# A change to a kernel

A Trainium2 kernel in raw Bass. Each change is traced through the code before it is run; then its result is given, and at the end why.

## The inputs

From the reference program:

~~~python
kernel_name = 'mk_xattn_ffn_d2_seqx_r4_bee8a3'
~~~

The reference program's inputs, by name, type and shape:

~~~text
x: float32 [16, 256, 256]
ctx_1024: float32 [16, 77, 256]
L0_ffn_gate_w: float32 [16, 256]
L0_ffn_gate_b: float32 [16]
L0_ffn_We1: float32 [16, 256, 128]
L0_ffn_be1: float32 [16, 128]
L0_ffn_We2: float32 [16, 128, 256]
L0_ffn_be2: float32 [16, 256]
L0_ffn_We3: float32 [16, 256, 128]
L0_ffn_be3: float32 [16, 128]
L0_ffn_ws1: float32 [256, 256]
L0_ffn_bs1: float32 [256]
L0_ffn_ws2: float32 [256, 256]
L0_ffn_bs2: float32 [256]
L0_ffn_ws3: float32 [256, 256]
L0_ffn_bs3: float32 [256]
L1_xattn_w_sim: float32 [768]
L1_xattn_b_sim: float32 [1]
L1_xattn_W_qv: float32 [1024, 256]
L1_xattn_b_qv: float32 [256]
L1_ffn_centroids: float32 [8, 256]
L1_ffn_ln_g: float32 [8, 256]
L1_ffn_ln_b: float32 [8, 256]
L1_ffn_w1: float32 [8, 1024, 256]
L1_ffn_b1: float32 [8, 1024]
L1_ffn_w2: float32 [8, 256, 1024]
L1_ffn_b2: float32 [8, 256]
~~~

## The kernel

This version passes the check below. Parts that the changes do not touch are left out, as marked.

~~~python
from contextlib import ExitStack
import numpy as np
import concourse.bass as bass
from concourse import mybir
ALU = mybir.AluOpType
ACT = mybir.ActivationFunctionType
AX = mybir.AxisListType
F32 = mybir.dt.float32
I32 = mybir.dt.int32
U32 = mybir.dt.uint32
P = 128
B, S, D = 16, 256, 256
C = 77
TOK = B * S
NT = TOK // P
TPB = S // P
KD = D // P
EPS = 1e-5
# ... lines 19 to 27 left out
C_ID, C_TRI, C_ONE, C_IOTA = 0, 128, 256, 384
# ... lines 29 to 38 left out
def flat3(ap):
    return ap.rearrange("p a k n -> p (a k) n")
def flat2(ap):
    return ap.rearrange("p a n -> p (a n)")
# ... lines 43 to 48 left out
U1 = 2
# ... lines 50 to 63 left out
        chain(dve.tensor_tensor(r["mask"], ohs[0], ohs[1], ALU.add))
# ... lines 65 to 81 left out
    for oh, slot in zip(ohs, slots):
# ... lines 83 to 89 left out
class Chain:
    def __init__(self, eng, sem, base=0):
        self.eng, self.sem, self.base, self.n = eng, sem, base, 0
    def __call__(self, ins):
        self.n += 1
        ins.then_inc(self.sem, 1)
        self.eng.wait_ge(self.sem, self.base + self.n)
# ... lines 97 to 99 left out
def build(nc, top, a, out):
    def sb(ctx, name, shape, dt=F32):
        return ctx.enter_context(nc.sbuf_tensor(name, shape, dt))
    def pb(ctx, name, shape, dt=F32):
        return ctx.enter_context(nc.psum_tensor(name, shape, dt))
    def sem(name):
        return top.enter_context(nc.semaphore(name))
    cst = sb(top, "cst", [P, C_WIDE])
    ident = cst[:, C_ID:C_ID + P]
    xres = sb(top, "xres", [P, NT, D])
    ctx_all = sb(top, "ctx_sb", [P, B, D])
    ctx_sb = ctx_all[0:C, :, :]
    mv = sb(top, "mv", [P, NT, 2])
    rstd = sb(top, "rstd", [P, NT])
    nmr = sb(top, "nmr", [P, NT])
    st6 = sb(top, "st6", [P, NT, 6])
    lnt = sb(top, "lnt", [P, 3, NT])
    rows = [sb(top, f"rows{g}", [P, 4, D]) for g in range(2)]
# ... lines 118 to 141 left out
    def norm_tile(dve, dst, t):
        return dve.tensor_scalar(dst, flat2(xres[:, bass.ds(t, 1), :]), rstd[:, bass.ds(t, 1)], nmr[:, bass.ds(t, 1)],
                                 ALU.mult, ALU.add)
    def rstd_steps(dve, chain, s_var, s_root):
        ve, t0, t1 = lnt[:, 0, :], lnt[:, 1, :], lnt[:, 2, :]
# ... lines 147 to 154 left out
    xs0 = nc.dram_tensor("xs0", [NTL0 * P, D], F32).ap()
    ys0 = nc.dram_tensor("ys0", [NTL0 * P, D], F32).ap()
    xs1 = nc.dram_tensor("xs1", [NTL1 * P, D], F32).ap()
    ys1 = nc.dram_tensor("ys1", [NTL1 * P, D], F32).ap()
# ... lines 159 to 161 left out
        for rows in (xs0, xs1):
# ... lines 163 to 177 left out
def phase_warp(nc, a, out_tok, k):
    sb, pb, sem = k["sb"], k["pb"], k["warp_sem"]
    cst, ident, xres, rstd, nmr, lnt, st6 = (k[n] for n in ("cst", "ident", "xres", "rstd", "nmr", "lnt", "st6"))
    x_tok, s_cst = k["x_tok"], k["s_cst"]
    with ExitStack() as ctx:
        ctx_sb = k["ctx_sb"]
        DSK = RPL * STEPS * WCOL
        RSK = (RPL + 1) * SKEW
        CH = (LANES - 1) * RPL * S
        arena = sb(ctx, "w_arena", [P, max(DSK + RSK, CH)])
# ... lines 188 to 203 left out
        xn = [k["rows"][u][:, 0:TPB, :] for u in range(2)]
        xT = [sb(ctx, f"w_xT{u}", [P, KD, S]) for u in range(2)]
# ... lines 206 to 222 left out
        s_ln, s_xnp, s_tp, s_xT, s_sq, s_dd, s_d2 = (sem("w_" + n) for n in ("ln", "xn", "tp", "xT", "sq", "dd", "d2"))
# ... lines 224 to 229 left out
        s_corner, s_st2 = k["sem"]("w_corner"), sem("w_st2")
# ... lines 231 to 286 left out
        def _(act):
# ... lines 288 to 295 left out
            def root(b, u, fresh=False):
# ... lines 297 to 312 left out
        def _(pe):
            pe.wait_ge(s_cst, 16)
            pe.wait_ge(c_in, 16)
            def turn(b, u, fresh=False):
                if not fresh:
                    pe.wait_ge(s_cTs, b - 1)
                pe.wait_ge(s_ctp, b + 1)
                for i in range(TPB):
                    for kb in range(KD):
                        ins = pe.transpose(tpx[u][:, kb, i * P:(i + 1) * P], xn[u][:, i, kb * P:(kb + 1) * P], ident)
                ins.then_inc(s_tp, 1)
                for kb in range(KD):
                    ins = pe.transpose(tpc[u][:, kb, 0:C], path[u][:, kb * P:(kb + 1) * P], ident[0:C, 0:C])
                ins.then_inc(s_cT, 1)
# ... lines 327 to 367 left out
        def _(dve):
# ... lines 369 to 376 left out
            def fetch(b, u):
                for i in range(TPB):
                    k["norm_tile"](dve, xn[u][:, i, :], b * TPB + i)
                dve.tensor_copy(path[u][:, :], flat2(ctx_sb[:, bass.ds(b, 1), :])).then_inc(s_ctp, 1)
            def turned(b, u):
                dve.wait_ge(s_tp, b + 1)
                dve.tensor_copy(xT[u][:, :, :], tpx[u][:, :, :]).then_inc(s_xT, 1)
                dve.wait_ge(s_cT, b + 1)
                dve.tensor_copy(cT[u][:, :, :], tpc[u][:, :, 0:C]).then_inc(s_cTs, 1)
# ... lines 386 to 414 left out
            mask = [max(q - 1, 0) for q in range(32)]
# ... lines 416 to 463 left out
            def stats(b):
                for i in range(TPB):
                    t = b * TPB + i
                    dve.bn_stats(flat2(st6[:, bass.ds(t, 1), :]), flat2(xres[:, bass.ds(t, 1), :])).then_inc(s_st2, 1)
# ... lines 468 to 482 left out
def phase_moe0(nc, a, out_tok, k):
    sb, pb, sem = k["sb"], k["pb"], k["sem"]
    cst, ident, xres, rstd, nmr, lnt = (k[n] for n in ("cst", "ident", "xres", "rstd", "nmr", "lnt"))
    xs, ys, rows, slots, wk = (k[n] for n in ("xs0", "ys0", "rows", "slots", "wk"))
    NE, G4 = E0, E0 // GRP
    NG = TOK // 512
    with ExitStack() as ctx:
        w13 = sb(ctx, "e_w13", [P, KD, NE, 2 * I0])
        w2 = sb(ctx, "e_w2", [P, NE, D])
        b13 = sb(ctx, "e_b13", [P, NE, 2 * I0])
        b2 = sb(ctx, "e_b2", [P, NE, D])
        ws1 = sb(ctx, "e_ws1", [P, KD, 2 * I0])
        ws3 = sb(ctx, "e_ws3", [P, KD, 2 * I0])
        ws2 = sb(ctx, "e_ws2", [P, KD, D])
        bs13 = sb(ctx, "e_bs13", [P, 2, KD])
        bs2 = sb(ctx, "e_bs2", [P, D])
        gw = sb(ctx, "e_gw", [P, KD, NE])
        gb = sb(ctx, "e_gb", [P, NE])
        xT = sb(ctx, "e_xT", [P, NG, KD * 512])
        xT4 = xT[:, :, :].rearrange("p g (k n) -> p g k n", k=KD)
        EARLY = 3
        xn = [rows[0][:, u, :] for u in range(4)]
# ... lines 505 to 511 stand in the diff
        xinT = [v.rearrange("p u (k n) -> p u k n", k=KD) for v in expert_buf(0, 1024)]
        yo, hb, sg, gT = expert_buf(2048, 1024), expert_buf(4096, 1024), expert_buf(6144, 512), expert_buf(7168, 512)
        big = [arena[:, 512 * i:512 * i + 512].rearrange("p (t e) -> p t e", e=NE) for i in range(6)]
        sr, scb, oh1, oh2, t3, mask = big[0], big[1], big[2], big[3], big[4], big[5]
        small = sb(ctx, "e_small", [P, 8, NT * G4])
# ... lines 517 to 519 left out
        r = {"totE": sr.rearrange("p t e -> p (t e)").rearrange("p (e t) -> p e t", e=NE), "t3": t3, "mask": mask,
             "cum": scb.rearrange("p t e -> p (t e)").rearrange("p (e t) -> p e t", e=NE), "sst": sb(ctx, "e_sst", [P, NE + 1])[:, :],
             "ti": sb(ctx, "e_ti", [P, NE], I32)[:, :], "red": small[:, 2, 0:NT],
             "cmp": arena[0:1, 0:NTL0 * NE].rearrange("p (t e) -> p t e", e=NE), "tsum": sb(ctx, "e_tsum", [1, NTL0])[:, :]}
        for i, n in enumerate(("cnt", "tl", "tend", "delta")):
            r[n] = small[:, 3 + i, 0:NE]
        bank = [pb(ctx, f"e_bank{u}", [P, 512]) for u in range(8)]
        w_in = [sem(f"e_w_in{i}") for i in range(5)]
        (s_st, s_var, s_root, s_dve, s_xn, s_tp, s_xT, s_xTall, s_gs, s_gate, s_exp, s_max, s_mask, s_rank, s_slot) = (
            sem("e_" + n) for n in ("st", "var", "root", "dve", "xn_s", "tp", "xT_s", "xTall", "gs", "gate", "exp", "max",
                                    "mask", "rank", "slot"))
        s_h1, s_si, s_h3, s_gsh, s_zp, s_z, s_row = (sem("e_" + n) for n in ("h1", "si", "h3", "gsh_s", "zp", "z", "row"))
        sct = [sem(f"e_sct{u}") for u in range(4)]
        x_in = [sem(f"e_x_in{g}") for g in range(2)]
        y_out = [sem(f"e_y_out{g}") for g in range(2)]
        s_xt, s_xe, s_hh, s_hb, s_sg, s_g, s_gt, s_ge, s_yp, s_yo = (
            sem("e_" + n) for n in ("xt", "xe", "hh", "hb_s", "sg_s", "g", "gt", "ge", "yp", "yo_s"))
        s_c0, s_gpool = sem("e_c0"), sem("e_gpool")
        NH = NTL0 // (2 * U0)
# ... lines 539 to 544 left out
        def _(sp):
            for old in k["old_sems"]:
                sp.sem_clear(old)
            sp.dma_start(gw[:, :, :], a["gate_w"]).then_inc(w_in[0], 16)
# ... lines 549 to 563 left out
            def load(h, g):
                sp.dma_start(rows[g][:, :, :], tiles(xs, h, g)).then_inc(x_in[g], 16)
# ... lines 566 to 568 left out
            def store(h, g):
                sp.wait_ge(s_yo, first(h, g) + U0)
                sp.dma_start(tiles(ys, h, g), yo[g]).then_inc(y_out[g], 16)
# ... lines 572 to 582 left out
            store(NH - 1, 0)
            store(NH - 1, 1)
            for g in range(2):
                sp.wait_ge(y_out[g], 16 * NH)
        @block.gpsimd
        def _(pool):
            with pool.Fori(0, EARLY) as g:
# ... lines 590 to 593 left out
            for t in range(NT):
                pool.wait_ge(s_row, t + 1)
                for i in range(K0):
                    pool.indirect_dma_start(out=xs, out_offset=bass.IndirectOffsetOnAxis(ap=slots[i][:, t:t + 1], axis=0),
                                            in_=xn[t % 4], in_offset=None).then_inc(sct[t % 4], 16)
        @block.scalar
# ... lines 600 to 610 stand in the diff
            with act.Fori(0, NG) as g:
                for i in range(KD):
                    act.wait_ge(s_h1, g * 4 + 2 * i + 1)
                    act.activation(ssh[i], bank[2 * i][:, :], ACT.Silu, bias=bs13[:, 0, i:i + 1]).then_inc(s_si, 1)
                    act.wait_ge(s_h1, g * 4 + 2 * i + 2)
                    act.activation(gsh[i], bank[2 * i + 1][:, :], ACT.Identity, bias=bs13[:, 1, i:i + 1]).then_inc(s_si, 1)
                for q in range(2):
                    act.wait_ge(s_zp, g * 2 + q + 1)
                    act.copy(flat2(xT[:, bass.ds(g, 1), q * 512:(q + 1) * 512]), bank[4 + q][:, :]).then_inc(s_z, 1)
            def turned_in(h, g):
                for u in range(U0):
                    act.wait_ge(s_xt, first(h, g) + u + 1)
                    act.copy(xinT[g][:, u, :, :], bank[4 * g + u][:, 0:D].rearrange("p (k n) -> p k n", k=KD)).then_inc(s_xe, 1)
# ... lines 624 to 627 left out
            def turned_gated(h, g):
                for u in range(U0):
                    act.wait_ge(s_gt, first(h, g) + u + 1)
                    act.copy(gT[g][:, u, :], bank[4 * g + u][:, 0:P]).then_inc(s_ge, 1)
# ... lines 632 to 636 left out
            silu(0, 0)
            half(0, 1, 0, 0)
            with act.Fori(1, NH) as h:
                half(h, 0, h - 1, 1)
                half(h, 1, h, 0)
            turned_gated(NH - 1, 1)
# ... lines 643 to 662 stand in the diff
                        for kb in range(KD):
                            ins = pe.matmul(bank[2 * i + j][:, :], w[:, kb, i * P:(i + 1) * P],
                                            flat2(flat2b(xT4[:, bass.ds(g, 1), kb:kb + 1, :])), start=(kb == 0), stop=(kb == KD - 1))
                        ins.then_inc(s_h1, 1)
                for q in range(4):
                    if q == 0 and not fresh:
                        pe.wait_ge(s_z, g * 2)
                    for i in range(KD):
                        pe.wait_ge(s_gated, (g_gated * 2) + i + 1)
                        ins = pe.matmul(bank[4 + q // 2][:, (q % 2) * D:(q % 2 + 1) * D], gsh[i][:, q * P:(q + 1) * P], ws2[:, i, :],
# ... lines 673 to 676 left out
            with pe.Fori(1, EARLY - 1) as g:
# ... lines 678 to 680 left out
            pe.matmul(bank[7][:, :], cst[:, C_ONE:C_ONE + P], mask.rearrange("p t e -> p (t e)"), start=True, stop=True).then_inc(s_rank, 1)
# ... lines 682 to 685 left out
            pe.wait_ge(s_z, 2 * NG)
            pe.wait_ge(s_slot, 1)
            pe.wait_ge(s_c0, 2 * NG)
# ... lines 689 to 703 left out
            def turn_gated(h, g):
                for u in range(U0):
                    pe.wait_ge(s_g, first(h, g) + u + 1)
                    pe.transpose(bank[4 * g + u][:, 0:P], sg[g][:, u, :], ident).then_inc(s_gt, 1)
            def out_rows(h, g, es):
                for u in range(U0):
                    pe.wait_ge(s_ge, first(h, g) + u + 1)
                    pe.matmul(bank[4 * g + u][:, D:2 * D], gT[g][:, u, :], flat2(w2[:, bass.ds(es[u], 1), :]), start=True, stop=True).then_inc(s_yp, 1)
# ... lines 712 to 722 left out
            with pe.Fori(1, NH) as h:
                es = half(h, 0, h - 1, 1)
                half(h, 1, h, 0, es)
            turn_gated(NH - 1, 1)
            out_rows(NH - 1, 1, experts(pe, NH - 1, 1))
        @block.vector
        def _(dve):
            chain = Chain(dve, s_dve)
# ... lines 731 to 747 stand in the diff
            dve.tensor_tensor(sr, sr, wide(mx), ALU.subtract).then_inc(s_max, 1)
            dve.wait_ge(s_exp, 1)
            chain(dve.tensor_reduce(mx, scb, AX.X, ALU.add))
            chain(dve.reciprocal(t1, mx))
            chain(dve.tensor_tensor(sr, scb, wide(t1), ALU.mult))
            chain(dve.tensor_tensor(scb, sr, gb[:, :].unsqueeze(1).to_broadcast([P, NT, NE]), ALU.add))
            v4 = scb.rearrange("p t (g e) -> p (t g) e", e=GRP)
            hi1, lo1, hi2, lo2, gs, gt = (small[:, i, :] for i in range(6))
# ... lines 756 to 759 left out
            chain(dve.tensor_tensor(gs, hi1, hi2, ALU.max))
# ... lines 761 to 763 left out
            chain(dve.tensor_tensor(gs, gs, gt, ALU.add))
# ... lines 765 to 786 left out
            def row(t):
                if t >= 4:
                    dve.wait_ge(sct[t % 4], 16 * K0 * (t // 4))
                k["norm_tile"](dve, xn[t % 4], t).then_inc(s_row, 1)
# ... lines 791 to 815 left out
            def biased(h, g, es):
                for u in range(U0):
                    dve.wait_ge(s_hh, first(h, g) + u + 1)
                    dve.tensor_tensor(hb[g][:, u, :], bank[4 * g + u][:, D:2 * D], flat2(b13[:, bass.ds(es[u], 1), :]), ALU.add).then_inc(s_hb, 1)
# ... lines 820 to 823 left out
            def results(h, g, es, fresh=False):
                if not fresh:
                    dve.wait_ge(y_out[g], h * 16)
                for u in range(U0):
                    dve.wait_ge(s_yp, first(h, g) + u + 1)
                    dve.tensor_tensor(yo[g][:, u, :], bank[4 * g + u][:, D:2 * D], flat2(b2[:, bass.ds(es[u], 1), :]), ALU.add).then_inc(s_yo, 1)
# ... lines 830 to 845 left out
def phase_xattn(nc, a, out_tok, k):
    sb, sem = k["sb"], k["sem"]
    pb = k["pb"]
    cst, ident, xres, st6, rows, slots, wk = (k[n] for n in ("cst", "ident", "xres", "st6", "rows", "slots", "wk"))
    ones = cst[:, C_ONE:C_ONE + P]
    TPP = 2 * TPB
    with ExitStack() as ctx:
# ... lines 853 to 866 left out
        gmx, erow, esum, battn, tmp = two("gmx", [1, 1]), two("erow", [1, S]), two("esum", [1, 2]), two("battn", [P, TPB]), two("tmp", [P, TPB, D])
        xn, hcT, hqT, prT, wp = (four(n, s) for n, s in (("xn", [P, TPB, D]), ("hcT", [P, KD, S]), ("hqT", [P, KD, S]),
# ... lines 869 to 872 left out
        gat = [sem(f"a_gat{u}") for u in range(4)]
# ... lines 874 to 877 left out
        NH = B // 4
# ... lines 879 to 888 left out
        def _(pool):
            for t in range(NT):
                if t >= 4:
                    pool.wait_ge(q["cb"], t - 3)
                for i in range(K0):
                    pool.indirect_dma_start(out=rows[i][:, t % 4, :], out_offset=None, in_=k["ys0"],
                                            in_offset=bass.IndirectOffsetOnAxis(ap=slots[i][:, t:t + 1], axis=0)
                                            ).then_inc(gat[t % 4], 16)
        @block.scalar
        def _(act):
            def root(p):
# ... lines 900 to 1034 left out
        def _(dve):
            CHAIN = 10
            def combine(p):
                for u in range(TPP):
                    t = p * TPP + u
                    xt = flat2(xres[:, bass.ds(t, 1), :])
                    dve.wait_ge(gat[u], 16 * K0 * (p + 1))
                    dve.scalar_tensor_tensor(xt, rows[0][:, u, :], wk[:, 0, bass.ds(t, 1)], xt, ALU.mult, ALU.add).then_inc(q["c0"], 1)
                for u in range(TPP):
                    t = p * TPP + u
                    xt = flat2(xres[:, bass.ds(t, 1), :])
                    dve.wait_ge(q["c0"], t + 1)
                    dve.scalar_tensor_tensor(xt, rows[1][:, u, :], wk[:, 1, bass.ds(t, 1)], xt, ALU.mult, ALU.add).then_inc(q["cb"], 1)
            def pair_stats(p):
                for u in range(TPP):
                    dve.bn_stats(st4[:, u, :], flat2(xres[:, bass.ds(p * TPP + u, 1), :])).then_inc(q["st"], 1)
            def variances(p):
                chain = Chain(dve, q["ln"], p * CHAIN)
                even, odd = st4[:, :, 0:3], st4[:, :, 3:6]
                dve.wait_ge(q["st"], p * TPP + TPP)
# ... lines 1055 to 1059 left out
                dve.tensor_tensor(ln[:, 4, :], ln[:, 1, :], ln[:, 2, :], ALU.add).then_inc(q["var"], 1)
            def normalise(p, g):
                chain = Chain(dve, q["ln"], p * CHAIN + 5)
                dve.wait_ge(q["root"], p + 1)
# ... lines 1064 to 1068 left out
                dve.scalar_tensor_tensor(ln[:, 8, :], ln[:, 0, :], -0.5, ln[:, 7, :], ALU.mult, ALU.mult).then_inc(q["nmr"], 1)
                dve.wait_ge(q["nmr"], p + 1)
                for u in range(2):
# ... lines 1072 to 1075 left out
                    ins.then_inc(q["xn"], 1)
            def finish(p, u):
                b = p * 2 + u
                dve.wait_ge(q["out"], b + 1)
                dve.tensor_tensor(tmp[u][:, :, :], O[u][:, :].rearrange("p (i d) -> p i d", i=TPB),
                                  bqv[:, :].unsqueeze(1).to_broadcast([P, TPB, D]), ALU.add).then_inc(q["tmp"], 1)
                dve.wait_ge(q["tmp"], b + 1)
                xb = xres[:, bass.ds(b * TPB, TPB), :]
                dve.tensor_tensor(xb, tmp[u][:, :, :], xb, ALU.add).then_inc(q["add"], 1)
            def final_stats(p, u):
                b = p * 2 + u
                for i in range(TPB):
                    dve.bn_stats(flat2(st6[:, bass.ds(b * TPB + i, 1), :]), flat2(xres[:, bass.ds(b * TPB + i, 1), :])).then_inc(q["fst"], 1)
            def half(p, g, before=None, settled=None, more=True):
# ... lines 1090 to 1101 left out
                for u in range(2):
# ... lines 1103 to 1105 left out
                    if more and u == 1:
                        dve.wait_ge(q["cb"], (p + 2) * TPP)
# ... lines 1108 to 1151 left out
            dve.wait_ge(q["cb"], TPP)
# ... lines 1153 to 1168 left out
def phase_moe1(nc, a, out_tok, k):
    sb, pb, sem = k["sb"], k["pb"], k["sem"]
    cst, ident, xres, rstd, nmr, lnt, st6, mv, w1 = (k[n] for n in ("cst", "ident", "xres", "rstd", "nmr", "lnt", "st6", "mv", "l1_w1"))
    xs, ys = k["xs1"], k["ys1"]
    NE = E1
    with ExitStack() as ctx:
        w2 = sb(ctx, "f_w2", [P, FB, NE, D])
        b1 = sb(ctx, "f_b1", [P, NE, FB])
        b2 = sb(ctx, "f_b2", [P, NE, D])
# ... lines 1178 to 1190 stand in the diff
        rs2, nm2 = sb(ctx, "f_rs2", [P, NT]), sb(ctx, "f_nm2", [P, NT])
        slot = sb(ctx, "f_slot", [P, NT], U32)
        etile = sb(ctx, "f_etile", [1, NTL1], I32)
        r = {"totE": big[3].rearrange("p t e -> p (t e)").rearrange("p (e t) -> p e t", e=NE), "t3": t3,
             "cum": big[4].rearrange("p t e -> p (t e)").rearrange("p (e t) -> p e t", e=NE), "sst": sb(ctx, "f_sst", [P, NE + 1])[:, :],
             "ti": sb(ctx, "f_ti", [P, NE], I32)[:, :], "red": sm[:, 3, :],
             "cmp": sb(ctx, "f_cmp", [1, NTL1, NE])[:, :, :], "tsum": sb(ctx, "f_tsum", [1, NTL1])[:, :]}
        for i, n in enumerate(("cnt", "tl", "tend", "delta")):
# ... lines 1199 to 1213 stand in the diff
        @block.sync
        def _(sp):
            sp.dma_start(cw[:, :, :], a["cw"]).then_inc(w_in[0], 16)
            for dst, name in ((b1[:, :, :], "b1"), (lgb[:, :, :], "lgb")):
                sp.dma_start(dst, a[name]).then_inc(w_in[1], 16)
            sp.dma_start(b2[:, :, :].rearrange("p e n -> p (e n)"), a["L1_ffn_b2"].rearrange("e n -> (e n)").partition_broadcast(P)).then_inc(w_in[1], 16)
# ... lines 1220 to 1225 left out
            def reload(h, u):
                sp.wait_ge(q["xt"], h * 2 + u - 1)
                load(h, u)
            def store(h, u):
                sp.wait_ge(q["yo"], h * 2 + u + 1)
                sp.dma_start(ys[bass.ds((h * 2 + u) * P, P), :], yo[u]).then_inc(y_out[u], 16)
# ... lines 1232 to 1241 left out
            store(NH - 2, 1)
            store(NH - 1, 0)
            store(NH - 1, 1)
            for t in range(0, NT, 4):
                sp.wait_ge(q["cb"], t + 4)
                sp.dma_start(out_tok[:, t:t + 4, :], xres[:, t:t + 4, :]).then_inc(s_res, 16)
            sp.wait_ge(s_res, 16 * NT // 4)
        @block.gpsimd
        def _(pool):
            pool.wait_ge(q["slot"], 1)
            for t in range(NT):
                pool.wait_ge(q["row"], t + 1)
                pool.indirect_dma_start(out=xs, out_offset=bass.IndirectOffsetOnAxis(ap=slot[:, t:t + 1], axis=0),
                                        in_=xn[t % 4], in_offset=None).then_inc(sct[t % 4], 16)
# ... lines 1256 to 1265 stand in the diff
            act.activation(lnt[:, 1, :], lnt[:, 0, :], ACT.Sqrt).then_inc(q["root"], 1)
            act.wait_ge(q["var2"], 1)
            act.activation(lnt[:, 1, :], lnt[:, 0, :], ACT.Sqrt).then_inc(q["root2"], 1)
            act.wait_ge(q["exp1"], 1)
            act.activation(alpha, top, ACT.Exp, scale=-1.0).then_inc(q["exp2"], 1)
            act.wait_ge(w_in[1], 16 * 7)
            act.wait_ge(q["slot"], 1)
            def turned_in(h, u, e):
                act.wait_ge(q["xt"], h * 2 + u + 1)
                for kb in range(KD):
                    act.activation(xT[u][:, kb, :], bank[4 * u + 2][:, kb * P:(kb + 1) * P], ACT.Identity,
                                   scale=flat2(lgb[:, bass.ds(e, 1), kb:kb + 1]), bias=flat2(lgb[:, bass.ds(e, 1), KD + kb:KD + kb + 1])).then_inc(q["xe"], 1)
            def inner(h, u):
                act.wait_ge(q["hh"], h * 2 + u + 1)
                act.copy(hs[u][:, 512:1024], bank[4 * u + 1][:, :]).then_inc(q["hs2"], 1)
            def rectified(h, u, e):
                act.wait_ge(q["t"], (h * 2 + u) * 2 + 2)
                for f in range(FB // 2, FB):
                    act.activation(hT[u][:, f, :], bank[4 * u + 3][:, (f - 4) * P:(f - 3) * P], ACT.Relu,
                                   bias=flat2(b1[:, bass.ds(e, 1), f:f + 1])).then_inc(q["ht2"], 1)
# ... lines 1286 to 1294 left out
            half(0, 1, 0, 0, e)
            with act.Fori(1, NH) as h:
                e = half(h, 0, h - 1, 1)
                half(h, 1, h, 0, e)
            rectified(NH - 1, 1, expert(act, NTL1 - 1))
# ... lines 1300 to 1316 stand in the diff
            pe.wait_ge(q["slot"], 1)
            pe.wait_ge(k["s_w1"], 16 * E1)
            pe.wait_ge(w_in[1], 16 * 7)
            def turn_in(h, u):
                pe.wait_ge(x_in[u], h * 16 + 16)
                for kb in range(KD):
                    ins = pe.transpose(bank[4 * u + 2][:, kb * P:(kb + 1) * P], xin[u][:, kb * P:(kb + 1) * P], ident)
                ins.then_inc(q["xt"], 1)
            def h1(h, u, e, fresh=False):
                if not fresh:
                    pe.wait_ge(q["yo"], h * 2 + u - 1)
                pe.wait_ge(q["xe"], (h * 2 + u + 1) * KD)
                for c in range(2):
                    for kb in range(KD):
                        ins = pe.matmul(bank[4 * u + c][:, :], xT[u][:, kb, :],
                                        flat2(flat2b(w1[:, kb:kb + 1, bass.ds(e, 1), c * 512:(c + 1) * 512])), start=(kb == 0), stop=(kb == KD - 1))
                ins.then_inc(q["hh"], 1)
            def turn_inner(h, u):
                pe.wait_ge(q["hs1"], h * 2 + u + 1)
                pe.wait_ge(q["hs2"], h * 2 + u + 1)
# ... lines 1337 to 1340 left out
            def out_rows(h, u, e):
                pe.wait_ge(q["ht1"], (h * 2 + u + 1) * (FB // 2))
                pe.wait_ge(q["ht2"], (h * 2 + u + 1) * (FB // 2))
                for f in range(FB):
                    ins = pe.matmul(bank[4 * u][:, 0:D], hT[u][:, f, :], flat2(flat2b(w2[:, f:f + 1, bass.ds(e, 1), :])), start=(f == 0), stop=(f == FB - 1))
                ins.then_inc(q["yp"], 1)
# ... lines 1347 to 1357 left out
            with pe.Fori(1, NH) as h:
                e = half(h, 0, h - 1, 1)
                half(h, 1, h, 0, e)
            turn_inner(NH - 1, 1)
            out_rows(NH - 1, 1, expert(pe, NTL1 - 1))
        @block.vector
        def _(dve):
            chain = Chain(dve, q["dve"])
# ... lines 1366 to 1390 stand in the diff
            chain(dve.tensor_tensor(tt, tt, t0, ALU.add))
# ... lines 1392 to 1399 stand in the diff
            dve.wait_ge(q["exp2"], 1)
            chain(dve.tensor_scalar(alpha, alpha, 1.0, None, ALU.add))
            chain(dve.reciprocal(alpha, alpha))
            assign_slots(dve, chain, r, (oh,), [slot[:, :]], etile[:, :], NE, NTL1,
# ... lines 1404 to 1413 stand in the diff
                dve.tensor_copy(hs[u][:, 0:512], bank[4 * u][:, :]).then_inc(q["hs1"], 1)
            def rectified(h, u, e):
                dve.wait_ge(q["t"], (h * 2 + u) * 2 + 1)
                for f in range(FB // 2):
                    dve.tensor_scalar(hT[u][:, f, :], bank[4 * u + 2][:, f * P:(f + 1) * P], flat2(b1[:, bass.ds(e, 1), f:f + 1]), 0.0,
                                      ALU.add, ALU.max).then_inc(q["ht1"], 1)
            def results(h, u, e, fresh=False):
                if not fresh:
                    dve.wait_ge(y_out[u], h * 16)
                dve.wait_ge(q["yp"], h * 2 + u + 1)
                dve.tensor_tensor(yo[u], bank[4 * u][:, 0:D], flat2(b2[:, bass.ds(e, 1), :]), ALU.add).then_inc(q["yo"], 1)
# ... lines 1425 to 1434 left out
            e = half(1, 0, 0, 1, fresh=True)
            half(1, 1, 1, 0, e)
            with dve.Fori(2, NH) as h:
                e = half(h, 0, h - 1, 1)
                half(h, 1, h, 0, e)
# ... lines 1440 to 1454 stand in the diff
        return m.reshape(-1, P, m.shape[-1]).transpose(1, 0, 2)
    we = np.concatenate([w["L0_ffn_We1"], w["L0_ffn_We3"]], axis=2)
    return {
        "gate_w": blocks(w["L0_ffn_gate_w"].T),
        "ws1": blocks(w["L0_ffn_ws1"]), "ws3": blocks(w["L0_ffn_ws3"]), "ws2": blocks(w["L0_ffn_ws2"]),
# ... lines 1460 to 1464 left out
        "wqv": w["L1_xattn_W_qv"].reshape(4, KD, P, D).transpose(2, 0, 1, 3),
        "cw": blocks(w["L1_ffn_centroids"].T),
        "l1_w1": w["L1_ffn_w1"].reshape(E1, F1, KD, P).transpose(3, 2, 0, 1),
        "l1_w2": w["L1_ffn_w2"].reshape(E1, D, FB, P).transpose(3, 2, 0, 1),
        "b1": w["L1_ffn_b1"].reshape(E1, FB, P).transpose(2, 0, 1),
        "lgb": np.concatenate([w["L1_ffn_ln_g"].reshape(E1, KD, P), w["L1_ffn_ln_b"].reshape(E1, KD, P)], axis=1).transpose(2, 0, 1),
        "b13": np.concatenate([w["L0_ffn_be1"], w["L0_ffn_be3"]], axis=1),
# ... lines 1472 to 1492 left out
~~~

## The check

Each version is built for the chip and then run in the instruction-level simulator with its race detector on. The run must end, and the outputs must be finite and agree with the reference within bounds. A version can fail by a data race, a semaphore race, a deadlock, NaN or inf, wrong values, a read of memory that it has not written, or a refusal by the build. The simulator fills memory that was never written with NaN and refuses most reads of bytes that still belong to an earlier tile.

## Change 1, to the kernel above

~~~diff
--- before.py
+++ after.py
@@ -505,7 +505,7 @@
         arena = sb(ctx, "e_arena", [P, 3072])
         shared_buf = [sb(ctx, f"e_sh{i}", [P, 1024]) for i in range(2)]
         gsh, ssh = ([buf[:, 512 * i:512 * i + 512] for i in range(KD)] for buf in shared_buf)
-        gate_xT = shared_buf[0][:, :].rearrange("p (u k n) -> p u k n", u=4, k=KD)
+        gate_xT = [buf[:, :].rearrange("p (c k n) -> p c k n", c=2, k=KD) for buf in shared_buf]
         def expert_buf(o, w):
             flat = xT[:, :, :].rearrange("p g n -> p (g n)")
             return [flat[:, o + w * g:o + w * (g + 1)].rearrange("p (u n) -> p u n", u=U0) for g in range(2)]
@@ -600,11 +600,12 @@
         def _(act):
             act.wait_ge(s_var, 1)
             act.activation(lnt[:, 1, :], lnt[:, 0, :], ACT.Sqrt).then_inc(s_root, 1)
-            with act.Fori(0, NG) as g:
-                for q in range(4):
-                    act.wait_ge(s_tp, g * 4 + q + 1)
-                    act.copy(flat3(xT4[:, bass.ds(g, 1), :, q * P:(q + 1) * P]),
-                             bank[q][:, 0:D].rearrange("p (k n) -> p k n", k=KD)).then_inc(s_xTall, 1)
+            with act.Fori(0, NG // 2) as h:
+                for u in range(2):
+                    for c in range(2):
+                        act.wait_ge(s_tp, h * 4 + u * 2 + c + 1)
+                        act.copy(flat3(xT4[:, bass.ds(h * 2 + u, 1), :, c * 256:(c + 1) * 256]),
+                                 bank[2 * u + c][:, :].rearrange("p (k n) -> p k n", k=KD)).then_inc(s_xTall, 1)
             act.wait_ge(s_max, 1)
             act.activation(scb, sr, ACT.Exp).then_inc(s_exp, 1)
             act.wait_ge(w_in[1], 64)
@@ -643,20 +644,42 @@
         @block.tensor
         def _(pe):
             pe.wait_ge(w_in[0], 32)
-            with pe.Fori(0, NT // 4) as h:
-                for q in range(4):
-                    pe.wait_ge(s_xn, h * 4 + q + 1)
+            def turn(g, u, fresh=False):
+                for c in range(2):
+                    if not fresh:
+                        pe.wait_ge(s_xTall, g * 2 + c - 3)
+                        pe.wait_ge(s_xT, g * 2 + c - 3)
+                    pe.wait_ge(s_xn, g * 2 + c + 1)
+                    for i in range(2):
+                        for kb in range(KD):
+                            ins = pe.transpose(bank[2 * u + c][:, kb * 256 + i * P:kb * 256 + (i + 1) * P],
+                                               rows[u][:, 2 * c + i, kb * P:(kb + 1) * P], ident)
+                    ins.then_inc(s_tp, 1)
+            def scores(g, u, fresh=False):
+                if not fresh:
+                    pe.wait_ge(s_gate, g - 1)
+                pe.wait_ge(s_xT, g * 2 + 2)
+                for w in range(4):
                     for kb in range(KD):
-                        ins = pe.transpose(bank[q][:, kb * P:(kb + 1) * P], xn[q][:, kb * P:(kb + 1) * P], ident)
-                    ins.then_inc(s_tp, 1)
-                for q in range(4):
-                    pe.wait_ge(s_xT, h * 4 + q + 1)
-                    for kb in range(KD):
-                        ins = pe.matmul(bank[4 + q][:, 0:NE], gate_xT[:, q, kb, :], gw[:, kb, :], start=(kb == 0), stop=(kb == KD - 1))
-                    ins.then_inc(s_gs, 1)
+                        ins = pe.matmul(bank[6 + u][:, w * NE:(w + 1) * NE], gate_xT[u][:, w // 2, kb, (w % 2) * P:(w % 2 + 1) * P], gw[:, kb, :],
+                                        start=(kb == 0), stop=(kb == KD - 1))
+                ins.then_inc(s_gs, 1)
+            turn(0, 0, fresh=True)
+            turn(1, 1, fresh=True)
+            scores(0, 0, fresh=True)
+            turn(2, 0)
+            scores(1, 1, fresh=True)
+            turn(3, 1)
+            scores(2, 0)
+            with pe.Fori(2, NT // 8) as h:
+                turn(h * 2, 0)
+                scores(h * 2 - 1, 1)
+                turn(h * 2 + 1, 1)
+                scores(h * 2, 0)
+            scores(NT // 4 - 1, 1)
             pe.wait_ge(w_in[1], 64)
-            pe.wait_ge(s_xTall, NT)
-            pe.wait_ge(s_gate, NT)
+            pe.wait_ge(s_xTall, 2 * NG)
+            pe.wait_ge(s_gate, NG)
             def shared(g, s_gated, g_gated, fresh=False):
                 for i in range(KD):
                     for j, w in enumerate((ws1, ws3)):
@@ -731,17 +754,38 @@
             k["aggregate"](dve, s_st)
             k["rstd_steps"](dve, chain, s_var, s_root)
             dve.wait_ge(w_in[0], 32)
-            with dve.Fori(0, NT // 4) as h:
-                for q in range(4):
-                    k["norm_tile"](dve, xn[q], h * 4 + q).then_inc(s_xn, 1)
-                for q in range(4):
-                    dve.wait_ge(s_tp, h * 4 + q + 1)
-                    dve.wait_ge(s_xTall, h * 4 + q + 1)
-                    dve.tensor_copy(gate_xT[:, q, :, :], bank[q][:, 0:D].rearrange("p (k n) -> p k n", k=KD)).then_inc(s_xT, 1)
-                for q in range(4):
-                    dve.wait_ge(s_gs, h * 4 + q + 1)
-                    dve.tensor_copy(flat2(sr[:, bass.ds(h * 4 + q, 1), :]), bank[4 + q][:, 0:NE]).then_inc(s_gate, 1)
-            dve.wait_ge(s_gate, NT)
+            def normal(g, u):
+                for i in range(4):
+                    ins = k["norm_tile"](dve, rows[u][:, i, :], g * 4 + i)
+                    if i % 2 == 1:
+                        ins.then_inc(s_xn, 1)
+            def turned(g, u):
+                for c in range(2):
+                    dve.wait_ge(s_tp, g * 2 + c + 1)
+                    dve.tensor_copy(gate_xT[u][:, c, :, :], bank[2 * u + c][:, :].rearrange("p (k n) -> p k n", k=KD)).then_inc(s_xT, 1)
+            def scores(g, u):
+                dve.wait_ge(s_gs, g + 1)
+                dve.tensor_copy(sr[:, bass.ds(g * 4, 4), :], bank[6 + u][:, 0:4 * NE].rearrange("p (t e) -> p t e", e=NE)).then_inc(s_gate, 1)
+            normal(0, 0)
+            normal(1, 1)
+            turned(0, 0)
+            normal(2, 0)
+            turned(1, 1)
+            normal(3, 1)
+            scores(0, 0)
+            with dve.Fori(1, NT // 8 - 1) as h:
+                turned(h * 2, 0)
+                normal(h * 2 + 2, 0)
+                scores(h * 2 - 1, 1)
+                turned(h * 2 + 1, 1)
+                normal(h * 2 + 3, 1)
+                scores(h * 2, 0)
+            turned(NT // 4 - 2, 0)
+            scores(NT // 4 - 3, 1)
+            turned(NT // 4 - 1, 1)
+            scores(NT // 4 - 2, 0)
+            scores(NT // 4 - 1, 1)
+            dve.wait_ge(s_gate, NT // 4)
             def wide(ap, n=NE):
                 return ap.unsqueeze(2).to_broadcast([P, NT, n])
             chain(dve.tensor_reduce(mx, sr, AX.X, ALU.max))
@@ -1178,13 +1222,14 @@
         lgb = sb(ctx, "f_lgb", [P, NE, 2 * KD])
         cw = sb(ctx, "f_cw", [P, KD, NE])
         xn = [k["rows"][0][:, u, :] for u in range(4)]
-        xT = [sb(ctx, f"f_xT{u}", [P, KD, P]) for u in range(4)]
+        xT = [sb(ctx, f"f_xT{u}", [P, KD, P]) for u in range(U1)]
         arena = k["ctx_all"][:, :, :].rearrange("p b d -> p (b d)")
         hs = [arena[:, 1024 * u:1024 * u + 1024] for u in range(U1)]
         hT = [arena[:, 2048 + 1024 * u:3072 + 1024 * u].rearrange("p (f n) -> p f n", f=FB) for u in range(U1)]
         yo = [k["rows"][1][:, u, :] for u in range(U1)]
         big = [arena[:, 256 * i:256 * i + 256].rearrange("p (t e) -> p t e", e=NE) for i in range(5)]
         aff, oh, t3 = big[0], big[1], big[2]
+        gate_xT = [arena[:, 2048 + 1024 * u:3072 + 1024 * u].rearrange("p (c k n) -> p c k n", c=2, k=KD) for u in range(2)]
         em = sb(ctx, "f_em", [P, NE])
         sm = sb(ctx, "f_sm", [P, 8, NT])
         top, t1, alpha = sm[:, 0, :], sm[:, 1, :], sm[:, 2, :]
@@ -1199,15 +1244,16 @@
             r[n] = sm[:, 4 + i, 0:NE]
         bank = [pb(ctx, f"f_bank{u}", [P, 512]) for u in range(8)]
         w_in = [sem(f"f_w_in{i}") for i in range(2)]
-        names = ("st var root dve xn tp xT gs gate var2 root2 exp1 exp2 mask rank slot row xt xe hh hs1 hs2 t ht1 ht2 yp yo cb add").split()
+        names = ("st var root dve xn tp xT gs gate var2 root2 exp1 exp2 mask rank slot row plus xt xe hh hs1 hs2 t ht1 ht2 yp yo cb").split()
         q = {n: sem("f_" + n) for n in names}
         sct = [sem(f"f_sct{u}") for u in range(4)]
-        gat = [sem(f"f_gat{u}") for u in range(4)]
+        gat = [sem(f"f_gat{u}") for u in range(8)]
         x_in = [sem(f"f_x_in{u}") for u in range(U1)]
         y_out = [sem(f"f_y_out{u}") for u in range(U1)]
         s_res = sem("f_res")
         block = ctx.enter_context(nc.Block())
         xin = xn
+        gbuf = [k["rows"][u // 4][:, u % 4, :] for u in range(8)]
         NH = NTL1 // 2
         def expert(eng, n):
             return eng.value_load(etile[0:1, bass.ds(n, 1)], min_val=0, max_val=NE - 1)
@@ -1256,10 +1302,10 @@
             for u in range(U1):
                 pool.wait_ge(y_out[u], 16 * NH)
             for t in range(NT):
-                if t >= 4:
-                    pool.wait_ge(q["cb"], t - 3)
-                pool.indirect_dma_start(out=xn[t % 4], out_offset=None, in_=ys,
-                                        in_offset=bass.IndirectOffsetOnAxis(ap=slot[:, t:t + 1], axis=0)).then_inc(gat[t % 4], 16)
+                if t >= 8:
+                    pool.wait_ge(q["cb"], t - 7)
+                pool.indirect_dma_start(out=gbuf[t % 8], out_offset=None, in_=ys,
+                                        in_offset=bass.IndirectOffsetOnAxis(ap=slot[:, t:t + 1], axis=0)).then_inc(gat[t % 8], 16)
         @block.scalar
         def _(act):
             act.wait_ge(q["var"], 1)
@@ -1300,17 +1346,38 @@
         @block.tensor
         def _(pe):
             pe.wait_ge(w_in[0], 16)
-            with pe.Fori(0, NT // 4) as h:
-                for i in range(4):
-                    pe.wait_ge(q["xn"], h * 4 + i + 1)
+            def turn(g, u, fresh=False):
+                for c in range(2):
+                    if not fresh:
+                        pe.wait_ge(q["xT"], g * 2 + c - 3)
+                    pe.wait_ge(q["xn"], g * 2 + c + 1)
+                    for i in range(2):
+                        for kb in range(KD):
+                            ins = pe.transpose(bank[2 * u + c][:, kb * 256 + i * P:kb * 256 + (i + 1) * P],
+                                               k["rows"][u][:, 2 * c + i, kb * P:(kb + 1) * P], ident)
+                    ins.then_inc(q["tp"], 1)
+            def scores(g, u, fresh=False):
+                if not fresh:
+                    pe.wait_ge(q["gate"], g - 1)
+                pe.wait_ge(q["xT"], g * 2 + 2)
+                for w in range(4):
                     for kb in range(KD):
-                        ins = pe.transpose(bank[i][:, kb * P:(kb + 1) * P], xn[i][:, kb * P:(kb + 1) * P], ident)
-                    ins.then_inc(q["tp"], 1)
-                for i in range(4):
-                    pe.wait_ge(q["xT"], h * 4 + i + 1)
-                    for kb in range(KD):
-                        ins = pe.matmul(bank[4 + i][:, 0:NE], xT[i][:, kb, :], cw[:, kb, :], start=(kb == 0), stop=(kb == KD - 1))
-                    ins.then_inc(q["gs"], 1)
+                        ins = pe.matmul(bank[6 + u][:, w * NE:(w + 1) * NE], gate_xT[u][:, w // 2, kb, (w % 2) * P:(w % 2 + 1) * P], cw[:, kb, :],
+                                        start=(kb == 0), stop=(kb == KD - 1))
+                ins.then_inc(q["gs"], 1)
+            turn(0, 0, fresh=True)
+            turn(1, 1, fresh=True)
+            scores(0, 0, fresh=True)
+            turn(2, 0)
+            scores(1, 1, fresh=True)
+            turn(3, 1)
+            scores(2, 0)
+            with pe.Fori(2, NT // 8) as h:
+                turn(h * 2, 0)
+                scores(h * 2 - 1, 1)
+                turn(h * 2 + 1, 1)
+                scores(h * 2, 0)
+            scores(NT // 4 - 1, 1)
             pe.wait_ge(q["mask"], 1)
             pe.matmul(bank[6][:, 0:NT * NE], cst[:, C_TRI:C_TRI + P], oh.rearrange("p t e -> p (t e)"), start=True, stop=True)
             pe.matmul(bank[7][:, 0:NT * NE], cst[:, C_ONE:C_ONE + P], oh.rearrange("p t e -> p (t e)"), start=True, stop=True).then_inc(q["rank"], 1)
@@ -1366,25 +1433,44 @@
             k["aggregate"](dve, q["st"])
             k["rstd_steps"](dve, chain, q["var"], q["root"])
             dve.wait_ge(w_in[0], 16)
-            with dve.Fori(0, NT // 4) as h:
+            def normal(g, u):
                 for i in range(4):
-                    k["norm_tile"](dve, xn[i], h * 4 + i).then_inc(q["xn"], 1)
-                for i in range(4):
-                    dve.wait_ge(q["xn"], h * 4 + i + 1)
-                    dve.bn_stats(flat2(st6[:, bass.ds(h * 4 + i, 1), :]), xn[i]).then_inc(q["st"], 1)
-                for i in range(4):
-                    dve.wait_ge(q["tp"], h * 4 + i + 1)
-                    dve.tensor_copy(xT[i][:, :, :], bank[i][:, 0:D].rearrange("p (k n) -> p k n", k=KD)).then_inc(q["xT"], 1)
-                for i in range(4):
-                    dve.wait_ge(q["gs"], h * 4 + i + 1)
-                    dve.tensor_copy(flat2(aff[:, bass.ds(h * 4 + i, 1), :]), bank[4 + i][:, 0:NE]).then_inc(q["gate"], 1)
-            dve.wait_ge(q["gate"], NT)
-            dve.wait_ge(q["st"], 2 * NT)
-            for t in range(NT):
-                dve.bn_aggr(mv[:, t, :], st6[:, t, :]).then_inc(q["st"], 1)
-            dve.wait_ge(q["st"], 3 * NT)
-            ve, t0, tt = lnt[:, 0, :], lnt[:, 1, :], lnt[:, 2, :]
-            dve.tensor_scalar(ve, mv[:, :, 1], EPS, None, ALU.add).then_inc(q["var2"], 1)
+                    ins = k["norm_tile"](dve, k["rows"][u][:, i, :], g * 4 + i)
+                    if i % 2 == 1:
+                        ins.then_inc(q["xn"], 1)
+            def turned(g, u):
+                for c in range(2):
+                    dve.wait_ge(q["tp"], g * 2 + c + 1)
+                    dve.tensor_copy(gate_xT[u][:, c, :, :], bank[2 * u + c][:, :].rearrange("p (k n) -> p k n", k=KD)).then_inc(q["xT"], 1)
+            def scores(g, u):
+                dve.wait_ge(q["gs"], g + 1)
+                dve.tensor_copy(aff[:, bass.ds(g * 4, 4), :], bank[6 + u][:, 0:4 * NE].rearrange("p (t e) -> p t e", e=NE)).then_inc(q["gate"], 1)
+            normal(0, 0)
+            normal(1, 1)
+            turned(0, 0)
+            normal(2, 0)
+            turned(1, 1)
+            normal(3, 1)
+            scores(0, 0)
+            with dve.Fori(1, NT // 8 - 1) as h:
+                turned(h * 2, 0)
+                normal(h * 2 + 2, 0)
+                scores(h * 2 - 1, 1)
+                turned(h * 2 + 1, 1)
+                normal(h * 2 + 3, 1)
+                scores(h * 2, 0)
+            turned(NT // 4 - 2, 0)
+            scores(NT // 4 - 3, 1)
+            turned(NT // 4 - 1, 1)
+            scores(NT // 4 - 2, 0)
+            scores(NT // 4 - 1, 1)
+            dve.wait_ge(q["gate"], NT // 4)
+            ve, t0, tt, mean2 = lnt[:, 0, :], lnt[:, 1, :], lnt[:, 2, :], sm[:, 3, :]
+            chain(dve.tensor_tensor(ve, mv[:, :, 1], rstd[:, :], ALU.mult))
+            chain(dve.tensor_tensor(ve, ve, rstd[:, :], ALU.mult))
+            dve.tensor_scalar(ve, ve, EPS, None, ALU.add).then_inc(q["var2"], 1)
+            chain(dve.tensor_tensor(mean2, mv[:, :, 0], rstd[:, :], ALU.mult))
+            chain(dve.tensor_tensor(mean2, mean2, nmr[:, :], ALU.add))
             dve.wait_ge(q["root2"], 1)
             chain(dve.reciprocal(tt, t0))
             chain(dve.tensor_tensor(tt, ve, tt, ALU.mult))
@@ -1392,8 +1478,9 @@
             chain(dve.tensor_scalar(tt, tt, 0.5, None, ALU.mult))
             chain(dve.reciprocal(t0, tt))
             chain(dve.tensor_tensor(rs2[:, :], rstd[:, :], t0, ALU.mult))
-            chain(dve.tensor_tensor(tt, nmr[:, :], mv[:, :, 0], ALU.subtract))
+            chain(dve.tensor_tensor(tt, nmr[:, :], mean2, ALU.subtract))
             chain(dve.tensor_tensor(nm2[:, :], tt, t0, ALU.mult))
+            chain(dve.tensor_scalar(rstd[:, :], rstd[:, :], 1.0, None, ALU.add))
             chain(dve.tensor_scalar(em[:, :], cst[:, C_IOTA:C_IOTA + NE], float(-NE), None, ALU.add))
             pick_first_max(dve, chain, oh, top, aff, em[:, :], t3, t1, NE)
             dve.engine_nop().then_inc(q["exp1"], 1)
@@ -1404,10 +1491,16 @@
                          bank[6][:, 0:NT * NE].rearrange("p (t e) -> p t e", e=NE), bank[7][:, 0:NT * NE].rearrange("p (t e) -> p t e", e=NE),
                          cst, q["mask"], q["rank"])
             dve.engine_nop().then_inc(q["slot"], 1)
+            def plus_norm(t):
+                dve.wait_ge(q["row"], t + 1)
+                dve.tensor_scalar(xres[:, t, :], xres[:, t, :], rstd[:, t:t + 1], nmr[:, t:t + 1], ALU.mult, ALU.add).then_inc(q["plus"], 1)
             for t in range(NT):
                 if t >= 4:
                     dve.wait_ge(sct[t % 4], 16 * (t // 4))
                 dve.tensor_scalar(xn[t % 4], xres[:, t, :], rs2[:, t:t + 1], nm2[:, t:t + 1], ALU.mult, ALU.add).then_inc(q["row"], 1)
+                if t >= 1:
+                    plus_norm(t - 1)
+            plus_norm(NT - 1)
             dve.wait_ge(w_in[1], 16 * 7)
             def inner(h, u):
                 dve.wait_ge(q["hh"], h * 2 + u + 1)
@@ -1440,15 +1533,11 @@
             e = expert(dve, NTL1 - 1)
             rectified(NH - 1, 1, e)
             results(NH - 1, 1, e)
-            for u in range(U1):
-                dve.wait_ge(y_out[u], 16 * NH)
-            add = Chain(dve, q["add"])
+            dve.wait_ge(q["plus"], NT)
             for t in range(NT):
-                xt, tmp = xres[:, t, :], yo[t % 2]
-                add(dve.tensor_scalar(tmp, xt, rstd[:, t:t + 1], nmr[:, t:t + 1], ALU.mult, ALU.add))
-                add(dve.tensor_tensor(xt, xt, tmp, ALU.add))
-                dve.wait_ge(gat[t % 4], 16 * (t // 4 + 1))
-                dve.scalar_tensor_tensor(xt, xn[t % 4], alpha[:, t:t + 1], xt, ALU.mult, ALU.add).then_inc(q["cb"], 1)
+                xt = xres[:, t, :]
+                dve.wait_ge(gat[t % 8], 16 * (t // 8 + 1))
+                dve.scalar_tensor_tensor(xt, gbuf[t % 8], alpha[:, t:t + 1], xt, ALU.mult, ALU.add).then_inc(q["cb"], 1)
 def lay_out(inputs):
     w = {n: np.asarray(v) for n, v in inputs.items()}
     def blocks(m):
~~~

### Trace

1. Hunks in order.
 - `gate_xT` (phase 0) becomes two views, one per 1024-column `shared_buf`.
 - ScalarE copies `bank[2 * u + c]`, all 512 columns, into `xT4`.
 - PE gets `turn`/`scores` on banks 0-3 and 6-7, pipelined over eight groups; the final waits become `2 * NG` and `NG`.
 - VectorE gets `normal`/`turned`/`scores`; `turned` waits only on `s_tp`.
 - Phase 1: `xT` shrinks to two buffers and `gate_xT` is placed in `arena`.
 - Semaphores: `plus` replaces `add`, and `gat` grows from 4 to 8. `gbuf` covers both `rows`.
 - The gather runs with depth eight.
 - PE and VectorE get the same group pipeline; the second statistics become algebra; `rstd` gains 1.
 - `plus_norm` is added, and the last loop keeps one operation per tile.

2. Shapes. TOK=4096, NT=32, NG=8, KD=2, and each group holds four tiles. Each bank receives columns `kb * 256 + i * P`, so its view is (k, n=256). `gate_xT[u][:, c]` is [P,2,256], and the ScalarE target `c * 256:(c + 1) * 256` of n=512 is [P,2,256] too. The scores read `w // 2`, `(w % 2) * P`, which selects tile w. All of these agree.

3. Do the phase 0 PE counts hold? `turn(0,0)` waits `s_xn` 1, 2, and `turn(1,1)` waits 3, 4. `turn(2,0)` waits `s_xTall` and `s_xT` at 1 then 2, which are the two copies of group 0 out of banks 0 and 1. `scores(2,0)` waits `s_gate` >= 1, the read of bank 6 for group 0. Trip h=2 runs turn 4, scores 3, turn 5, scores 4; h=3 runs turn 6, scores 5, turn 7, scores 6; the tail is scores 7. Totals are `s_xTall` 16, `s_xT` 16 and `s_gate` 8, matching the final waits.

4. Can VectorE and PE block each other? VectorE runs normal 0, 1, turned 0, normal 2, turned 1, normal 3, scores 0. Its loop at h=1 runs turned 2, normal 4, scores 1, turned 3, normal 5, scores 2; h=2 runs 4, 6, 3, 5, 7, 4; the tail is turned 6, scores 5, turned 7, scores 6 and 7. Turned 2 needs `s_tp` 5 and 6 from turn 2, whose normals and copies lie earlier. Scores 1 needs PE scores 1, which needs `s_xT` 4, already given by turned 1. No cycle appears.

5. Buffer reuse. `normal(2,0)` overwrites `rows[0]` after `turned(0,0)` saw `s_tp` 2, so those transposes have finished. `turned(2,0)` overwrites `gate_xT[0]` after VectorE scores 0 saw `s_gs` 1, so the matmuls reading it are complete. `shared_buf` is next written by ScalarE `ssh` after `s_h1`, and PE issues that matmul only after `s_gate` 8. These reuses are ordered.

6. Four start/stop groups in bank 6 or 7 are issued one after another. Each `start` clears bits but not data, and every earlier group has finished accumulating, so its values remain.

7. Who reads banks 0-3 in phase 0, and is each pair ordered? PE completes group 0, c=0 and `s_tp` becomes 1. ScalarE is at `act.wait_ge(s_tp, h * 4 + u * 2 + c + 1)`, value 1, and then copies `bank[0][:, :]`. VectorE is at `dve.wait_ge(s_tp, g * 2 + c + 1)`, also value 1, and then copies `bank[2 * u + c][:, :]`, the same bank 0 on all 128 partitions. The removed loop had `dve.wait_ge(s_xTall, h * 4 + q + 1)` between the two. In the new `turned` no wait names `s_xTall`, and ScalarE has no wait on `s_xT`. The same value releases both engines.

8. Does another wait restore the order? `pe.wait_ge(s_xTall, g * 2 + c - 3)` protects the next PE write of that bank, two groups later. It says nothing about the two readers. At g=4, c=1, both engines wait for `s_tp` 10 and then read bank 1; at g=7, c=1, both wait for 16 and read bank 3. VectorE may arrive late where `normal` holds it, but nothing enforces that. For group 1, `normal(2, 0)` only shifts the timing.

9. Are two reads harmless? The Trainium skill's page on PSUM states that a ScalarE read with a VectorE read on one bank and quadrant collides as well, on every execute measured. Hardware does not arbitrate, and the readers get wrong data. The pair in step 7 is exactly that.

10. Phase 1 gating. Only VectorE reads banks 0-3 there, so the collision does not recur. `gate_xT` sits at arena columns 2048-4095, while `big` ends at 1280; `hT` takes that region only after gating. `xT[u]` is indexed with u below 2.

11. Statistics. var of the normalised rows is var·rstd², and their mean is mean·rstd+nmr, as written. `mean2` is `sm[:, 3, :]`, shared with `r["red"]`, but it is consumed before `assign_slots`. The `ve` read by `tt` follows `root2`, itself after `var2`. `rstd` gains 1 after `rs2` has been formed.

12. Does `plus_norm` spoil the row sent out? Row t is read into `xn[t % 4]` with `q["row"]`, and `plus_norm(t)` waits `q["row"]` >= t+1 before rewriting `xres[:, t, :]`. It yields x·(rstd+1)+nmr, the former sum. The end waits `plus` 32.

13. Gather. t=8 waits `cb` >= 1, the consumer of slot 0; t=31 waits 24, the consumer of t=23. The consumer waits `16 * (t // 8 + 1)` on `gat[t % 8]`. `rows[1]` slots 0 and 1 were `yo`, and the pool waits `16 * NH` on both `y_out` first. Nothing remains open there.

14. Weighing. Counts, reuse and algebra close. The fault is the unordered ScalarE and VectorE reads of banks 0-3 in the first MoE gate, met from the first groups. A PSUM bank conflict is expected as the first failure. The doubt is whether the detector reports a pair of reads; if it does not, the version would likely pass.

Verdict before the run: it fails with a data race (chance of passing: 36 in 100).

### Result

The version failed with a data race.

~~~text
PsumBankConflict: PSUM bank conflict (core 0): Activation READ(e_bank0) and the earlier DVE READ(e_bank0) both use PSUM bank 0, partitions 0-31, and nothing orders them: the earlier instruction is DVE instruction #632 and engine Activation is only synchronized with DVE instructions through #625.
Prior Instruction I-3215 : DVE TensorCopy wait:S[e_tp]>=1 out=[dt.float32@e_sh0_set:[[1024, 128], [1, 512]]] in=[dt.float32@e_bank0_set:[[512, 128], [1, 512]]]  update:S[e_xT_s]++1
Current Instruction I-1884 : ACT TensorCopy out=[dt.float32@e_xT_set:R[Activation_tmp_1891][[8192, 128], [512, 2], [1, 256]]] in=[dt.float32@e_bank0_set:[[512, 128], [1, 512]]]  update:S[e_xTall]++1
~~~

## Trying a fix

Step 7 found it: the message's DVE #632 is the first phase 0 `turned` copy, released by `e_tp` >= 1, unordered with Activation's `e_bank0` read. Activation knows DVE only through #625. Waiting on `s_xTall` in `turned` orders all four banks; the phase 1 gating has one reader.

~~~diff
--- before.py
+++ after.py
@@ -763,4 +763,5 @@
                 for c in range(2):
                     dve.wait_ge(s_tp, g * 2 + c + 1)
+                    dve.wait_ge(s_xTall, g * 2 + c + 1)
                     dve.tensor_copy(gate_xT[u][:, c, :, :], bank[2 * u + c][:, :].rearrange("p (k n) -> p k n", k=KD)).then_inc(s_xT, 1)
             def scores(g, u):
~~~

ScalarE's copy of group g, part c, is increment g * 2 + c + 1 of `s_xTall`, so VectorE reads each bank after it. PE already waits for both copies before rewriting the bank. No cycle arises, since ScalarE waits only on `s_tp` there and the last count needed is 16. The remaining risk is a fault in phase 1 or in left-out lines that the early stop hid; the printed counts and buffer reuse close. Chance of passing: 88 in 100.

The patched version passed the check.

The run confirms that `turned` with the `s_xTall` wait passes the whole check; the patched version was not run on a chip. The patch cures the fault. It restores the order of the two readers and keeps the rest of the change, giving up only the overlap of ScalarE's and VectorE's reads of one bank. A ScalarE wait on `s_xT` before its copy would order the same pair the other way round.

## Why change 1 failed

The rule is that two different engines may not be on one PSUM bank and quadrant at once, a read against a read included. The check enforces it, and the Trainium skill's PSUM page, already cited in step 9, agrees. A wait on the PE's increment releases both readers and orders neither.

Before the change, `dve.wait_ge(s_xTall, h * 4 + q + 1)` after the `s_tp` wait made ScalarE's read finish first. By that page a chip would raise the collision error and mostly return wrong data if the reads overlap in time.

The trace in hindsight. The forecast was right. Step 7 decided it, by setting the two `s_tp` waits side by side and noting the dropped `s_xTall` wait; step 8 ruled out PE's later waits as a cure, and step 9 brought in the read-against-read rule. The open doubt, whether the detector reports two reads, is settled: it does. The stated chance of 36 was high for a pair that nothing orders. The trace named no second fault. Steps 10 to 13 concern later parts that the failing run does not test; the patched version keeps them and passes, though no run tested them alone.

To carry over. When a change rewrites the waits of two engines that both copy from the same PSUM bank, check that some wait orders the two readers against each other, since a shared wait on the PE's increment orders neither against the other, and two reads of one bank and quadrant collide if they overlap.
